# A change to a kernel

A Trainium2 kernel in raw Bass. Each change is traced through the code before it is run; then its result is given, and at the end why.

## The inputs

From the reference program:

~~~python
kernel_name = 'mk_macaron_d1_jaxref_r8_1d2403'
_drawn_inputs = setup_inputs
def setup_inputs(seed: int=0):
    np.random.seed(seed)
    _w = jnp.asarray
    def _L0_attn_setup():
        import jax, jax.numpy as jnp
        import numpy as np
        FP32_EPS = 1.1920929e-07
        def rms_norm(x):
            return x * jax.lax.rsqrt(jnp.mean(x * x, axis=-1, keepdims=True) + FP32_EPS)
        key = jax.random.key(seed)
        k1, k2, k3, k4 = jax.random.split(key, 4)
        n_embd, n_qkv = (128, 128)
        B, T = (4, 1024)
        def casted_init(k, out_f, in_f):
            s = 3.0 ** 0.5 * in_f ** (-0.5)
            return jax.random.uniform(k, (out_f, in_f), jnp.float32, -s, s)
        return {'x': jax.random.normal(k1, (B, T, n_embd), jnp.float32), 'w_qkv': casted_init(k2, 3 * n_qkv, n_embd), 'w_swiglu': casted_init(k3, 2 * n_embd, n_qkv), 'w_out': casted_init(k4, n_embd, n_embd)}
    _L0_attn_in = _L0_attn_setup()
    def _L0_ffn_setup():
        import jax, jax.numpy as jnp
        import numpy as np
        B, S, D, F, E, NS, K = (2, 128, 128, 512, 8, 8, 2)
        FS = F // NS
        key = jax.random.key(seed)
        ks = jax.random.split(key, 8)
        scale = 0.02
        return {'hidden_states': jax.random.normal(ks[0], (B, S, D), jnp.float32), 'gate_W': jax.random.normal(ks[1], (E, D), jnp.float32) * scale, 'w1_e': jax.random.normal(ks[2], (E, D, F), jnp.float32) * scale, 'w3_e': jax.random.normal(ks[3], (E, D, F), jnp.float32) * scale, 'w2_e': jax.random.normal(ks[4], (E, F, D), jnp.float32) * scale, 'w1_s': jax.random.normal(ks[5], (NS, D, FS), jnp.float32) * scale, 'w3_s': jax.random.normal(ks[6], (NS, D, FS), jnp.float32) * scale, 'w2_s': jax.random.normal(ks[7], (NS, FS, D), jnp.float32) * scale}
    _L0_ffn_in = _L0_ffn_setup()
    _d = {'L0_attn_x': _L0_attn_in['x'], 'L0_attn_w_qkv': _L0_attn_in['w_qkv'], 'L0_attn_w_swiglu': _L0_attn_in['w_swiglu'], 'L0_attn_w_out': _L0_attn_in['w_out'], 'L0_ffn_gate_W': _L0_ffn_in['gate_W'], 'L0_ffn_w1_e': _L0_ffn_in['w1_e'], 'L0_ffn_w3_e': _L0_ffn_in['w3_e'], 'L0_ffn_w2_e': _L0_ffn_in['w2_e'], 'L0_ffn_w1_s': _L0_ffn_in['w1_s'], 'L0_ffn_w3_s': _L0_ffn_in['w3_s'], 'L0_ffn_w2_s': _L0_ffn_in['w2_s']}
    _x0 = _d['L0_attn_x']
    _d['L0_attn_x'] = jax.random.normal(jax.random.fold_in(jax.random.key(seed), 1), (16, 256, 128), dtype=_x0.dtype)
    del _x0
    return _d
def setup_inputs(seed=0):
    import zlib
    import numpy as np
    out = dict(_drawn_inputs(seed))
    spreads = {}
    factors = {'L0_attn_w_qkv': 5.879,
     'L0_attn_w_swiglu': 5.195,
     'L0_attn_w_out': 5.105,
     'L0_ffn_gate_W': 8.0,
     'L0_ffn_w1_e': 8.0,
     'L0_ffn_w3_e': 8.0,
     'L0_ffn_w2_e': 8.0,
     'L0_ffn_w1_s': 8.0,
     'L0_ffn_w3_s': 8.0,
     'L0_ffn_w2_s': 8.0}
    for name, (base, spread) in spreads.items():
        noise = np.random.default_rng([zlib.crc32(name.encode()), seed]).standard_normal(out[name].shape)
        drawn = base * np.exp(spread * noise) if base else spread * noise
        out[name] = jnp.asarray(drawn.astype(out[name].dtype))
    for name, factor in factors.items():
        out[name] = (out[name] * factor).astype(out[name].dtype)
    return out
~~~

## The kernel

This version passes the check below. Parts that the changes do not touch are left out, as marked.

~~~python
import concourse.bass as bass
from concourse import mybir
from contextlib import ExitStack
P = 128
D = 128
NT = 4096
TILES = NT // P
E = 8
TOPK = 2
F = 512
FT = F // P
CH = 4
CHUNKS = TILES // CH
# ... lines 14 to 26 stand in the diff
ROW = D + TOPK
LN_EPS = 1e-5
# ... lines 29 to 31 left out
WCOLS = 1024
WPARTS = E * F // WCOLS
# ... lines 34 to 41 left out
FRONT = [7, 6]
# ... lines 43 to 54 left out
LN_STEPS = {}
# ... lines 56 to 58 left out
POOL_END = BATCHES + max(lag for _, lag in POOL_STAGES)
POOL_AHEAD = sum(len(chunks) for k, chunks in LN_STEPS.items() if k < POOL_END)
LN_AHEAD = sum(len(chunks) for chunks in LN_STEPS.values())
TURNED_STEP = {20: (0, 1), 21: (2,), 22: (3,), 23: (4,), 24: (5,)}
# ... lines 63 to 68 left out
i32 = mybir.dt.int32
ALU = mybir.AluOpType
ACT = mybir.ActivationFunctionType
X_AXIS = mybir.AxisListType.X
class Step:
    def __init__(self, r, u, unroll, first):
        self.r, self.u, self.unroll, self.first = r, u, unroll, first
        self.i = r * unroll + u
    @classmethod
    def of(cls, i, unroll):
        return cls(i // unroll, i % unroll, unroll, i)
    def past(self, n):
        return self.first >= n or not isinstance(self.r, int)
    def over(self, n):
        return self.r * (self.unroll // n) + self.u // n
def pipelined(eng, stages, count, unroll, guard=2, at=None, straight=False):
    deepest = max(d for _, d in stages)
    head = count if straight else -(-(deepest + guard) // unroll) * unroll
    def static(k):
        if at and k in at:
            at[k]()
        for stage, d in stages:
            i = k - d
            if 0 <= i < count:
                stage(Step.of(i, unroll))
    for k in range(min(head, count)):
        static(k)
    if count > head:
        with eng.Fori(0, (count - head) // unroll) as r:
            for u in range(unroll):
                for stage, d in stages:
                    k = head + u - d
                    stage(Step(r + k // unroll, k % unroll, unroll, k))
    for k in range(count, count + deepest):
        static(k)
class Chain:
    def __init__(self, eng, sem):
        self.eng, self.sem, self.n = eng, sem, 0
    def then(self, instruction):
        instruction.then_inc(self.sem, 1)
        self.n += 1
        self.eng.wait_ge(self.sem, self.n)
def macaron(nc, x, w_qkvT, w_swigluT, w_outT, gateT, w1_e, w3_e, w2_e, w1_s, w3_s, w2_s, out):
    ctx = ExitStack()
    with ctx:
        def sb(name, shape, dt=fp32):
            return ctx.enter_context(nc.sbuf_tensor(name, shape, dt))
        def ps(name, shape, dt=fp32):
            return ctx.enter_context(nc.psum_tensor(name, shape, dt))
        def sem(name):
            return ctx.enter_context(nc.semaphore(name))
        tokens = nc.dram_tensor("tokens", [NT, ROW], fp32, kind="Internal").ap()
# ... lines 121 to 130 left out
        X = sb("X", [P, TILES, D])
        W13H = sb("W13H", [P, 2, E * F], fp32r)
        memory = overlaid([("W13", [P, 2, E * F], fp32)], [("YF", [P, TOPK, TILES, D], fp32)],
                          [("W13L", [P, 2, E * F], fp32r)])
        W13, W13L, YF = memory["W13"], memory["W13L"], memory["YF"]
        W2 = sb("W2", [P, E * FT * D])
        W13SH = sb("W13SH", [P, 2, F], fp32r)
        memory = overlaid([("W13S", [P, 2, F], fp32)], [("W13SL", [P, 2, F], fp32r)])
# ... lines 139 to 144 left out
        ident = sb("ident", [P, P])
        ones = sb("ones", [P, P])
        upto = sb("upto", [P, P])
        before = sb("before", [P, P], bf16)
# ... lines 149 to 155 stand in the diff
        minus_half = sb("minus_half", [P, 3 * TB])
        rms_eps = sb("rms_eps", [P, 2, TB])
# ... lines 158 to 161 left out
        row_a = sb("row_a", [P, TILES])
        row_b = sb("row_b", [P, TILES])
# ... lines 164 to 183 stand in the diff
        at_stats = sb("at_stats", [P, 2, TB, 6])
# ... lines 185 to 191 left out
        qk_ss = sb("qk_ss", [P, 2, 2, TB])
        memory = overlaid(
# ... lines 194 to 200 stand in the diff
        prob = memory["prob"]
        cand = memory["cand"]
        onehot = [memory[f"onehot{k}"] for k in range(TOPK)]
# ... lines 204 to 216 stand in the diff
        memory = overlaid(
            [("Y", [P, 4, TOPK, TB, D], fp32), ("XNT", [P, NT], fp32)],
            [("hs", [P, 2, FT, CH * P], fp32),
             ("at_place", [P, DEEP, BATCH, P], bf16),
             ("in_tile", [P, DEEP, BATCH, TILES_R], bf16),
# ... lines 222 to 226 left out
        silu = memory["silu"]
# ... lines 228 to 230 left out
        memory = overlaid(
            [("xn", [P, 2, TB, D], fp32),
# ... lines 233 to 239 left out
             ("ya", [P, 2, TB, D], fp32),
             ("yT", [P, 2, TB * P], fp32),
# ... lines 242 to 248 stand in the diff
        sq = memory["sq"]
        wkv = memory["wkv"]
# ... lines 251 to 257 left out
        ag = memory["ag"]
        ha = memory["ha"]
# ... lines 260 to 265 stand in the diff
        psT = ps("psT", [P, 512])
        psY = ps("psY", [P, 512])
        x_in = [sem(f"x_in{c}") for c in range(CHUNKS)]
        small_in = sem("small_in")
        experts_in = sem("experts_in")
# ... lines 271 to 278 stand in the diff
        ln_stat = sem("ln_stat")
        ln_scaled = sem("ln_scaled")
# ... lines 281 to 294 left out
        w_off_done = sem("w_off_done")
# ... lines 296 to 302 left out
        g_full = sem("g_full")
        u_full = sem("u_full")
        silu_done = sem("silu_done")
        h_done = sem("h_done")
        sh_full = sem("sh_full")
        sh_added = sem("sh_added")
        rows_in = [sem(f"rows_in{p}") for p in range(RING)]
        xT_psum = sem("xT_psum")
        xT_done = sem("xT_done")
        xT_link = sem("xT_link")
# ... lines 313 to 320 stand in the diff
        y_sent = [sem(f"y_sent{p}") for p in range(2)]
        y_in = [sem(f"y_in{p}") for p in range(4)]
# ... lines 323 to 359 left out
        last_y = [psY, psT]
        block = ctx.enter_context(nc.Block())
        CONSTS = 13
        SHARED = CHUNKS * FT
        front = [chunks * FT for chunks in FRONT]
        def shared_at(l, k):
# ... lines 366 to 374 stand in the diff
            return 16 * (GT * whole - (GT - LAST) * short)
        def wait_apart(eng, semaphore, value):
            if isinstance(value, int):
# ... lines 378 to 388 left out
        def _(sp):
# ... lines 390 to 399 left out
            for l in range(2):
# ... lines 401 to 406 left out
                for p in range(2):
                    sp.wait_ge(y_sent[p], sent(l, p, GROUPS // 2))
# ... lines 409 to 433 left out
        def _(pool):
            one = Chain(pool, const_link)
            pool.memset(ones[:, :], 1.0).then_inc(consts, 1)
# ... lines 437 to 445 left out
            pool.affine_select(out=ident[:, :], in_=ident[:, :], compare_op=ALU.not_equal, fill=1.0,
                               base=0, pattern=[[-1, P]], channel_multiplier=1).then_inc(consts, 1)
            pool.affine_select(out=upto[:, :], in_=upto[:, :], compare_op=ALU.is_ge, fill=0.0,
                               base=0, pattern=[[1, P]], channel_multiplier=-1).then_inc(consts, 1)
            pool.affine_select(out=before[:, :], in_=before[:, :], compare_op=ALU.is_gt, fill=0.0,
                               base=0, pattern=[[1, P]], channel_multiplier=-1).then_inc(consts, 1)
            pool.iota(own_row[:, :], pattern=[[P, TILES_R]], base=TOPK * NT + 1, channel_multiplier=1,
                      allow_small_or_imprecise_dtypes=True).then_inc(consts, 1)
            pool.iota(column[:, :], pattern=[[1, P]], base=0, channel_multiplier=0,
                      allow_small_or_imprecise_dtypes=True).then_inc(consts, 1)
            pool.iota(partition[:, :], pattern=[[0, 1]], base=0, channel_multiplier=1,
# ... lines 457 to 463 stand in the diff
                pool.wait_ge(ln_stat, s.i + (l * CHUNKS + 1))
                pool.tensor_tensor(ln_rstd[:, s.u, :], ln_var[:, s.u, :], minus_half[:, 0:CH], ALU.pow)\
                    .then_inc(ln_scaled, 1)
            def add_routed(s):
                xs = X[:, bass.ds(s.i * TB, TB), :]
                pool.wait_ge(y_in[s.u % 4], 16 * TOPK * (s.over(4) + 1))
                if s.first == 0:
                    pool.wait_ge(sh_added, FRONT[0])
                if s.first == FRONT[0] * CH // TB:
                    pool.wait_ge(sh_added, CHUNKS)
                pool.tensor_tensor(xs, xs, Y[:, s.u % 4, 0, :, :], ALU.add).then_inc(add_link, 1)
                wait_apart(pool, add_link, s.i + 1)
                pool.tensor_tensor(xs, xs, Y[:, s.u % 4, 1, :, :], ALU.add).then_inc(routed_added, 1)
            for l in range(2):
# ... lines 478 to 486 left out
                for c in range(CHUNKS + LOW_LAG[l]):
# ... lines 488 to 491 left out
                    if c >= LOW_LAG[l]:
                        low_xnT(Step.of(c - LOW_LAG[l], 2))
                if l == 0:
# ... lines 495 to 501 stand in the diff
                pool.wait_ge(table_done, l + 1)
                pool.wait_ge(u_full, shared_at(l, RING * FT - 1) + 1)
                def fetch_row(g, t):
                    if t == 0 and g >= RING:
# ... lines 506 to 514 stand in the diff
                        pool.wait_ge(y_sent[g % 2], sent(l, g % 2, GROUPS // 2 - 1))
                    if last and t < LAST - 1:
                        pool.wait_ge(y_part, (LAST - 1) * l + t + 1)
                    elif last or t == 0:
                        pool.wait_ge(y_done, GROUPS * l + g + 1)
                    tile = g * GT + t
                    pool.indirect_dma_start(
                        results, bass.IndirectOffsetOnAxis(ap=target[:, tile:tile + 1], axis=0),
                        yout[:, g % 2, t, :], None).then_inc(y_sent[g % 2], 16)
# ... lines 524 to 533 left out
                def mean_square(s):
# ... lines 535 to 544 left out
                    pool.tensor_tensor(at_eps[:, u, :, :], at_ms[:, u, 2, :].unsqueeze(1).to_broadcast([P, 2, TB]),
                                       rms_eps[:, :, :], ALU.mult).then_inc(rms_terms, 1)
                def residual(s):
                    wait_apart(pool, xn_ready, s.i + 1)
                    xs = X[:, bass.ds(s.i * TB, TB), :]
                    pool.tensor_tensor(xs, xs, xn[:, s.u % 2, :, :], ALU.add).then_inc(xres_done, 1)
# ... lines 551 to 561 left out
                if l == 0:
# ... lines 563 to 569 left out
                    pipelined(pool, [(stages[n], d) for n, d in POOL_STAGES], BATCHES, 4, straight=True,
                              at={k: scale_ahead(chunks) for k, chunks in LN_STEPS.items() if k < POOL_END})
        @block.vector
        def _(dve):
            dve.wait_ge(consts, CONSTS)
            route = Chain(dve, route_link)
            def wide(ap, shape):
                return ap.unsqueeze(2).to_broadcast(shape)
            TE = [P, TILES, E]
            ET = [P, E, TILES]
            def stats(l, s):
# ... lines 581 to 584 left out
                base = 2 * CHUNKS * l
# ... lines 586 to 588 left out
                dve.wait_ge(ln_link, base + 2 * s.i + 1)
# ... lines 590 to 592 left out
                dve.wait_ge(ln_link, base + 2 * s.i + 2)
# ... lines 594 to 602 left out
            for l in range(2):
                def gated(hidden, s, turn):
                    dve.wait_ge(silu_done, turn + 1)
                    dve.wait_ge(u_full, turn + 1)
                    dve.tensor_tensor(hidden, silu[:, s.u % 2, :], psU[:, s.u % 2, :], ALU.mult).then_inc(h_done, 1)
                def gated_shared(s):
                    if s.past(2 * FT) and s.u % FT == 0:
                        dve.wait_ge(sh_full, s.over(FT) + (CHUNKS * l - 1))
# ... lines 611 to 613 left out
                def add_shared(c):
                    dve.wait_ge(sh_full, c + (CHUNKS * l + 1))
                    xs = X[:, c * CH:(c + 1) * CH, :].rearrange("p t d -> p (t d)")
                    dve.scalar_tensor_tensor(xs, psH[:, c % 2, :], 0.25 / NS, xs, ALU.mult, ALU.add)\
                       .then_inc(sh_added, 1)
# ... lines 619 to 651 left out
                dve.tensor_reduce(second[:, :], logit[:, :, :], X_AXIS, ALU.max).then_inc(second_found, 1)
# ... lines 653 to 659 left out
                dve.tensor_copy(chosen_rows[:, :], base[:, :]).then_inc(picked, 1)
                dve.wait_ge(expd, l + 1)
                route.then(dve.tensor_reduce(row_a[:, :], prob[:, :, :], X_AXIS, ALU.add))
                route.then(dve.reciprocal(row_b[:, :], row_a[:, :]))
                dve.tensor_scalar(XN[:, :, D], row_b[:, :], 0.25, None, ALU.mult)
                dve.scalar_tensor_tensor(XN[:, :, D + 1], row_b[:, :], 0.25, second_exp[:, :], ALU.mult, ALU.mult)\
                   .then_inc(gates_done, 1)
                shared_steps(1)
# ... lines 668 to 681 stand in the diff
                                                        ALU.add, ALU.add))
                    route.then(dve.tensor_tensor_scan(cum[:, :, :].rearrange(flat), not_first[:, :, :].rearrange(flat),
                                                      chosen[:, :, :].rearrange(flat), 0.0,
                                                      ALU.mult, ALU.add))
# ... lines 686 to 696 left out
                def batch(b):
                    at = slice(b * BATCH, (b + 1) * BATCH)
# ... lines 699 to 703 left out
                    cmp3 = [P, BATCH, TILES_R]
                    dve.tensor_tensor(in_tile[:, b % DEEP, :, :], column[:, 0:TILES_R].unsqueeze(1).to_broadcast(cmp3),
                                      wide(pos_part[:, 1, at], cmp3), ALU.is_equal).then_inc(tile_made, 1)
                    for m in range(BATCH):
                        i = dve.tensor_scalar(at_place[:, b % DEEP, m, :], column[:, :],
# ... lines 709 to 719 stand in the diff
                    place, rest = psT[:, 0:TILES_R], psT[:, TILES_R:2 * TILES_R]
                    first, spare = is_choice[:, 0, :], is_choice[:, 0, :]
                    other = is_choice[:, 1, :]
                    route.then(dve.tensor_copy(spare, place))
                    route.then(dve.scalar_tensor_tensor(found[:, :], rest, float(P), spare, ALU.mult, ALU.add))
# ... lines 725 to 735 left out
                    dve.tensor_scalar(first, other, -1.0, 1.0, ALU.mult, ALU.add).then_inc(choices_made, 1)
                slots_of()
                def copy_xT(s):
                    if s.u % GT:
                        return
                    g, par = s.over(GT), s.u // GT
# ... lines 742 to 754 stand in the diff
                       .then_inc(xT_done, 1)
                taken = 0
                for k in range(SHARED):
                    if k == front[l] + 6 % FT:
                        copy_xT(Step.of(0, 2 * GT))
# ... lines 760 to 767 left out
                def gated_routed(s):
# ... lines 769 to 777 stand in the diff
                def copy_y_last(par, t):
# ... lines 779 to 785 stand in the diff
                        return
                    if s.u % GT != GT - 1:
                        return
                    g, par = s.over(GT), s.u // GT
# ... lines 790 to 797 stand in the diff
                    added = [0]
                    def add_half():
                        c, k = halves[added[0]]
                        if k == 0:
                            dve.wait_ge(yf_in[c], 16 * TOPK)
                        elif k > 0:
                            dve.wait_ge(last_link, (added[0] + 1) // 2)
                        if c >= FRONT[1] and (k == TOPK - 1 or c < CHUNKS - 1):
                            dve.wait_ge(sh_added, CHUNKS + c + 1)
# ... lines 807 to 809 left out
                        i.then_inc(last_link if k < TOPK - 1 else last_added, 1)
                    def add_sums(n):
# ... lines 812 to 814 left out
                        dve.tensor_tensor(xs, xs, last_y[n % 2][:, :], ALU.add).then_inc(last_added_sums, 1)
# ... lines 816 to 873 left out
                def scale_q(s):
                    dve.wait_ge(y_link, s.i * 2 + 1)
                    dve.scalar_tensor_tensor(ysc[:, s.u, :, :], tq[:, s.u, :, :], 1.0, rec[:, s.u, :, :],
                                             ALU.add, ALU.mult).then_inc(y_link, 1)
# ... lines 878 to 910 left out
                pipelined(dve, [(stages[n], d) for n, d in DVE_STAGES], BATCHES, 2, straight=True,
                          at={k: ln_ahead(chunks) for k, chunks in LN_STEPS.items()})
        @block.scalar
        def _(act):
            act.wait_ge(consts, CONSTS)
            for l in range(2):
# ... lines 917 to 925 left out
                def high_xnT(s):
                    act.wait_ge(logits_done, s.i + (CHUNKS * l + 1))
                    chunk = bass.ds(s.i * CH * P, CH * P)
                    act.activation(XNTH[:, chunk], XNT[:, chunk], ACT.Copy).then_inc(xnT_high, 1)
                if l == 0:
                    act.wait_ge(small_in, 64)
                    act.activation(W13SH[:, :, :], W13S[:, :, :], ACT.Copy).then_inc(ws_high, 1)
                def silu_of(s, turn):
                    act.wait_ge(g_full, turn + 1)
                    if turn >= 2:
                        act.wait_ge(h_done, turn - 1)
                    act.activation(silu[:, s.u % 2, :], psG[:, s.u % 2, :], ACT.Silu).then_inc(silu_done, 1)
# ... lines 938 to 962 left out
                else:
                    high = 0
# ... lines 965 to 982 left out
                for k in range(taken + 1, SHARED):
                    if k < front[l]:
                        silu_shared(k)
# ... lines 986 to 1005 stand in the diff
                    continue
                def copy_anT(s):
# ... lines 1008 to 1010 left out
                    act.activation(anT[:, s.u % 2, :], psT[:, 0:TB * P], ACT.Copy).then_inc(anT_done, 1)
# ... lines 1012 to 1038 left out
                def copy_yT(s):
# ... lines 1040 to 1042 left out
                    act.activation(yT[:, s.u % 2, :], psT[:, TB * P:2 * TB * P], ACT.Copy).then_inc(yT_done, 1)
                def tanh_g(s):
                    act.wait_ge(uv_psum, s.i + 1)
                    act.activation(tg[:, s.u % 2, :], psU[:, 1, 256:512], ACT.Tanh, scale=0.5).then_inc(tg_done, 1)
                stages = {"copy_yT": copy_yT, "tanh_g": tanh_g, "weights": weights, "copy_anT": copy_anT,
                          "squares": squares, "denominator": denominator}
                def copy_turned(c):
                    act.wait_ge(xnT_psum, CHUNKS + c + 1)
                    act.activation(XNT[:, c * CH * P:(c + 1) * CH * P], psG[:, c % 2, :], ACT.Copy).then_inc(xnT_done, 1)
# ... lines 1052 to 1064 left out
                pipelined(act, [(stages[n], d) for n, d in ACT_STAGES], BATCHES, 4, straight=True,
                          at={k: ahead(k) for k in range(act_end)})
# ... lines 1067 to 1069 left out
        def _(pe):
            pe.wait_ge(consts, CONSTS)
            pe.wait_ge(small_in, 64)
            def product(out, a_high, a_low, b_high, b_low):
                pe.matmul(out, a_high, b_high, start=True, stop=False)
                pe.matmul(out, a_high, b_low, start=False, stop=False)
# ... lines 1076 to 1084 stand in the diff
                    f = s.u % FT
                    if l == 0 and s.i == 0:
                        pe.wait_ge(ws_split, 1)
                    if f == 0:
                        pe.wait_ge(xnT_split, s.over(FT) + (CHUNKS * l + 1))
                    chunk = bass.ds(s.over(FT) * CH * P, CH * P)
                    tile = slice(f * P, (f + 1) * P)
                    turn = shared_at(l, s.i)
                    if s.past(2):
                        pe.wait_ge(silu_done, turn - 1)
                    product(psG[:, s.u % 2, :], W13SH[:, 0, tile], W13SL[:, 0, tile], XNTH[:, chunk], XNTL[:, chunk])\
                        .then_inc(g_full, 1)
                    if s.past(2):
                        pe.wait_ge(h_done, turn - 1)
                    product(psU[:, s.u % 2, :], W13SH[:, 1, tile], W13SL[:, 1, tile], XNTH[:, chunk], XNTL[:, chunk])\
                        .then_inc(u_full, 1)
# ... lines 1101 to 1125 left out
                def out_shared(s):
                    if s.u % FT:
                        return
                    c, par = s.over(FT), s.u // FT
                    pe.wait_ge(h_done, shared_at(l, s.i) + FT)
                    if s.past(2 * FT):
                        pe.wait_ge(sh_added, c + (CHUNKS * l - 1))
# ... lines 1133 to 1142 left out
                def batch(b):
                    pe.wait_ge(place_made, BATCHES_P * l + b + 1)
                    pe.wait_ge(pair_made, BATCHES_P * l + b + 1)
                    for m in range(BATCH):
                        i = pe.matmul(psT[:, 0:2 * TILES_R], at_place[:, b % DEEP, m, :],
                                      pair[:, b % DEEP, m, :, :].rearrange("p a j -> p (a j)"),
                                      start=(b + m == 0), stop=(b == BATCHES_P - 1 and m == BATCH - 1))
                    i.then_inc(batch_used, 1)
                def transpose_rows(s):
# ... lines 1152 to 1160 stand in the diff
                    for _ in range(PLAN[l].get(k - PLAN_LAG, 0)):
                        batch(batches)
                        batches += 1
                    if k < front[l]:
                        in_shared(Step.of(k, 2 * FT))
# ... lines 1166 to 1171 left out
                pe.wait_ge(w_off_done, l + 1)
                pe.wait_ge(experts_in, 48)
# ... lines 1174 to 1225 stand in the diff
                        pe.wait_ge(y_done, 2 * GROUPS)
                    if n >= 2:
                        pe.wait_ge(last_added_sums, n - 1)
                    chunk = slice(PE_CHUNKS[n] * CH, (PE_CHUNKS[n] + 1) * CH)
# ... lines 1230 to 1266 left out
                def cumulate(s):
# ... lines 1268 to 1270 left out
                    part = [wkv[:, s.u, t, :, :].rearrange("p a d -> p (a d)") for t in range(TB)]
# ... lines 1272 to 1329 left out
                pipelined(pe, [(stages[n], d) for n, d in PE_STAGES], BATCHES, 2, straight=True,
                          at={k: ahead(k) for k in TURNED_STEP})
# ... lines 1332 to 1362 left out
~~~

## The check

Each version is built for the chip and then run in the instruction-level simulator with its race detector on. The run must end, and the outputs must be finite and agree with the reference within bounds. A version can fail by a data race, a semaphore race, a deadlock, NaN or inf, wrong values, a read of memory that it has not written, or a refusal by the build. The simulator fills memory that was never written with NaN and refuses most reads of bytes that still belong to an earlier tile.

## Change 1, to the kernel above

~~~diff
--- before.py
+++ after.py
@@ -14,13 +14,16 @@
 SEQ = 256
 BATCHES = NT // SEQ
 TB = SEQ // P
-TILES_R = TOPK * NT // P + E
+PT = 2
+PAIR = PT * P
+PAIRS = TOPK * NT // PAIR + E - 1
+RUN = PT * PAIRS
+TILES_R = RUN
 GT = 4
-GROUPS = TILES_R // GT
-RUN = TOPK * NT // P + E - 1
+GROUPS = -(-RUN // GT)
 LAST = RUN - GT * (GROUPS - 1)
 RING = 3
-SEND_LAG = RING + 1
+SEND_LAG = RING + 2
 BATCH = 4
 DEEP = 4
 BATCHES_P = TOPK * TILES // BATCH
@@ -149,7 +152,7 @@
         ones16 = sb("ones16", [P, P], bf16)
         rev_e = sb("rev_e", [P, E])
         not_first = sb("not_first", [P, E, TILES])
-        tile_no = sb("tile_no", [P, TILES_R])
+        pair_no = sb("pair_no", [P, PAIRS])
         own_row = sb("own_row", [P, TILES_R])
         column = sb("column", [P, P], bf16)
         partition = sb("partition", [P, 1])
@@ -164,20 +167,20 @@
         second = sb("second", [P, TILES])
         second_exp = sb("second_exp", [P, TILES])
         chosen_rows = sb("chosen_rows", [P, E], bf16)
-        tile_bits = sb("tile_bits", [P, 2, E], i32)
-        ntile = sb("ntile", [P, E])
+        pair_bits = sb("pair_bits", [P, 2, E], i32)
+        npair = sb("npair", [P, E])
         tend = sb("tend", [P, E])
         tstart = sb("tstart", [P, E])
         base = sb("base", [P, E])
-        tile_e = sb("tile_e", [P, TILES_R])
-        w_off = sb("w_off", [P, TILES_R], i32)
+        pair_e = sb("pair_e", [P, PAIRS])
+        w_off = sb("w_off", [P, PAIRS], i32)
         posf = sb("posf", [P, TOPK, TILES])
         pos = sb("pos", [P, TOPK, TILES], i32)
         pos_bits = sb("pos_bits", [P, 2, TOPK, TILES], i32)
         pos_part = sb("pos_part", [P, 2, TOPK * TILES])
         is_choice = sb("is_choice", [P, TOPK, TILES_R])
         gate_parts = sb("gate_parts", [P, 2, GT, TOPK])
-        gate = sb("gate", [P, 2, GT])
+        gate = sb("gate", [P, RING, GT])
         found = sb("found", [P, TILES_R])
         source = sb("source", [P, TILES_R], i32)
         target = sb("target", [P, TILES_R], i32)
@@ -194,7 +197,7 @@
             [("xTH", [P, 2, GT, P], fp32r), ("xTL", [P, 2, GT, P], fp32r)],
             [(name, [P, TILES, E], fp32) for name in ("logit", "prob", "cand", "onehot0", "onehot1", "pick")] +
             [(name, [P, E, TILES], fp32) for name in ("chosen", "cum")] +
-            [("tile_cmp", [P, TILES_R, E], fp32)])
+            [("pair_cmp", [P, PAIRS, E], fp32)])
         xTH = memory["xTH"]
         xTL = memory["xTL"]
         logit = memory["logit"]
@@ -204,13 +207,11 @@
         pick = memory["pick"]
         chosen = memory["chosen"]
         cum = memory["cum"]
-        tile_cmp = memory["tile_cmp"]
+        pair_cmp = memory["pair_cmp"]
         memory = overlaid(
-            [("hr", [P, 2, F], fp32),
-             ("hT", [P, 2, FT, P], fp32),
+            [("hT", [P, 2, FT, PAIR], fp32),
              ("yout", [P, 2, GT, D], fp32)],
             [("XN", [P, TILES, ROW], fp32)])
-        hr = memory["hr"]
         hT = memory["hT"]
         yout = memory["yout"]
         XN = memory["XN"]
@@ -242,7 +243,13 @@
              ("tg", [P, 2, TB * P], fp32),
              ("ag", [P, 2, TB * P], fp32),
              ("ha", [P, 2, TB * P], fp32)],
-            [("rows", [P, RING, GT, ROW], fp32)],
+            [("rows", [P, RING, GT, ROW], fp32),
+             ("gap", [P, 4 * CH * P - RING * GT * ROW], fp32),
+             ("w_low1", [P, 2, F], fp32r),
+             ("last_chunks", [P, (CHUNKS - 6) * CH * P], fp32),
+             ("w_high0", [P, 2, F], fp32r),
+             ("w_low0", [P, 2, F], fp32r),
+             ("w_high1", [P, 2, F], fp32r)],
             [("XNTL", [P, NT], fp32r), ("XNTH", [P, NT], fp32r)])
         xn = memory["xn"]
         anT = memory["anT"]
@@ -260,6 +267,8 @@
         XNTH = memory["XNTH"]
         XNTL = memory["XNTL"]
         rows = memory["rows"]
+        w_high = [memory[f"w_high{n}"] for n in range(2)]
+        w_low = [memory[f"w_low{n}"] for n in range(2)]
         psG = ps("psG", [P, 2, 512])
         psU = ps("psU", [P, 2, 512])
         psH = ps("psH", [P, 2, 512])
@@ -271,8 +280,9 @@
         attn_in = sem("attn_in")
         ws_high = sem("ws_high")
         ws_split = sem("ws_split")
-        w_high = sem("w_high")
+        high_made = sem("high_made")
         w_split = sem("w_split")
+        pair_weights = sem("pair_weights")
         consts = sem("consts")
         const_link = sem("const_link")
         ln_link = sem("ln_link")
@@ -313,8 +323,6 @@
         table_link = sem("table_link")
         choices_made = sem("choices_made")
         gate_link = sem("gate_link")
-        hT_psum = sem("hT_psum")
-        hT_done = sem("hT_done")
         y_psum = sem("y_psum")
         y_done = sem("y_done")
         y_part = sem("y_part")
@@ -366,9 +374,11 @@
             return l * (SHARED + RUN) + (k if k < front[l] else RUN + k)
         first_routed = [l * (SHARED + RUN) + front[l] for l in range(2)]
         def fetched(l, g):
-            whole = l * GROUPS // RING + g // RING + 1
-            short = (l if g % RING == (GROUPS - 1) % RING else 0) + (1 if g == GROUPS - 1 else 0)
-            return 16 * (GT * whole - (GT - LAST) * short)
+            turn = l * GROUPS + g
+            short = sum(1 for n in range(turn % RING, turn + 1, RING) if n % GROUPS == GROUPS - 1)
+            return 16 * (GT * (turn // RING + 1) - (GT - LAST) * short)
+        def slot(l, g):
+            return (l * GROUPS + g) % RING
         def sent(l, par, groups):
             whole = l * GROUPS // 2 + groups
             short = 0 if par != (GROUPS - 1) % 2 else l + (1 if groups == GROUPS // 2 else 0)
@@ -457,7 +467,7 @@
                       allow_small_or_imprecise_dtypes=True).then_inc(consts, 1)
             pool.iota(rev_e[:, :], pattern=[[-1, E]], base=E, channel_multiplier=0,
                       allow_small_or_imprecise_dtypes=True).then_inc(consts, 1)
-            pool.iota(tile_no[:, :], pattern=[[1, TILES_R]], base=0, channel_multiplier=0,
+            pool.iota(pair_no[:, :], pattern=[[1, PAIRS]], base=0, channel_multiplier=0,
                       allow_small_or_imprecise_dtypes=True).then_inc(consts, 1)
             pool.wait_ge(consts, CONSTS)
             def scale_ln(l, s):
@@ -495,7 +505,7 @@
                     pool.wait_ge(place_made, BATCHES_P)
                     for j in range(2 * WPARTS):
                         w, cols = j % 2, bass.ds(j // 2 * WCOLS, WCOLS)
-                        pool.wait_ge(w_high, j + 1)
+                        pool.wait_ge(high_made, j + 1)
                         pool.tensor_tensor(W13L[:, w, cols], W13[:, w, cols],
                                            W13H[:, w, cols].bitcast(fp32), ALU.subtract).then_inc(w_split, 1)
                 pool.wait_ge(tokens_out, 16 * CHUNKS * (l + 1))
@@ -506,9 +516,9 @@
                         pool.wait_ge(xT_done, GROUPS * l + g - RING + 1)
                     tile = g * GT + t
                     pool.indirect_dma_start(
-                        rows[:, g % RING, t, :], None, tokens,
+                        rows[:, slot(l, g), t, :], None, tokens,
                         bass.IndirectOffsetOnAxis(ap=source[:, tile:tile + 1], axis=0))\
-                        .then_inc(rows_in[g % RING], 16)
+                        .then_inc(rows_in[slot(l, g)], 16)
                 def send_result(g, t):
                     last = g == GROUPS - 1
                     if last and t == 0:
@@ -668,14 +678,14 @@
                 def slots_of():
                     flat = "p e i -> p (e i)"
                     dve.wait_ge(ranked, l + 1)
-                    route.then(dve.tensor_scalar(tile_bits[:, 0, :], psY[:, E:2 * E], float(P - 1), None, ALU.add))
-                    route.then(dve.tensor_scalar(tile_bits[:, 1, :], tile_bits[:, 0, :], P.bit_length() - 1, None,
+                    route.then(dve.tensor_scalar(pair_bits[:, 0, :], psY[:, E:2 * E], float(PAIR - 1), None, ALU.add))
+                    route.then(dve.tensor_scalar(pair_bits[:, 1, :], pair_bits[:, 0, :], PAIR.bit_length() - 1, None,
                                                  ALU.logical_shift_right))
-                    route.then(dve.tensor_copy(ntile[:, :], tile_bits[:, 1, :]))
-                    route.then(dve.tensor_tensor_scan(tend[:, :], ones[:, 0:E], ntile[:, :], 0.0,
+                    route.then(dve.tensor_copy(npair[:, :], pair_bits[:, 1, :]))
+                    route.then(dve.tensor_tensor_scan(tend[:, :], ones[:, 0:E], npair[:, :], 0.0,
                                                       ALU.mult, ALU.add))
-                    route.then(dve.tensor_tensor(tstart[:, :], tend[:, :], ntile[:, :], ALU.subtract))
-                    dve.scalar_tensor_tensor(base[:, :], tstart[:, :], float(P), psY[:, 0:E], ALU.mult, ALU.add)\
+                    route.then(dve.tensor_tensor(tstart[:, :], tend[:, :], npair[:, :], ALU.subtract))
+                    dve.scalar_tensor_tensor(base[:, :], tstart[:, :], float(PAIR), psY[:, 0:E], ALU.mult, ALU.add)\
                        .then_inc(ranks_read, 1)
                     dve.wait_ge(ranks_read, l + 1)
                     route.then(dve.scalar_tensor_tensor(chosen[:, :, 0], base[:, :], -1.0, chosen[:, :, 0],
@@ -709,11 +719,11 @@
                                               pos_part[:, 0, b * BATCH + m:b * BATCH + m + 1], None, ALU.is_equal)
                     i.then_inc(place_made, 1)
                 def experts():
-                    cmp3 = [P, TILES_R, E]
-                    route.then(dve.tensor_tensor(tile_cmp[:, :, :], wide(tile_no[:, :], cmp3),
+                    cmp3 = [P, PAIRS, E]
+                    route.then(dve.tensor_tensor(pair_cmp[:, :, :], wide(pair_no[:, :], cmp3),
                                                  tend[:, :].unsqueeze(1).to_broadcast(cmp3), ALU.is_ge))
-                    route.then(dve.tensor_reduce(tile_e[:, :], tile_cmp[:, :, :], X_AXIS, ALU.add))
-                    dve.tensor_scalar(w_off[:, :], tile_e[:, :], float(E - 1), float(F),
+                    route.then(dve.tensor_reduce(pair_e[:, :], pair_cmp[:, :, :], X_AXIS, ALU.add))
+                    dve.tensor_scalar(w_off[:, :], pair_e[:, :], float(E - 1), float(F),
                                       ALU.min, ALU.mult).then_inc(w_off_done, 1)
                 def table():
                     dve.wait_ge(batch_used, BATCHES_P * (l + 1))
@@ -742,13 +752,13 @@
                     dve.wait_ge(xT_psum, g + (GROUPS * l + 1))
                     dve.wait_ge(choices_made, l + 1)
                     n = min(GT, RUN - g * GT)
-                    dve.tensor_tensor(gate_parts[:, par, 0:n, :], rows[:, g % RING, 0:n, D:ROW],
+                    dve.tensor_tensor(gate_parts[:, par, 0:n, :], rows[:, slot(l, g), 0:n, D:ROW],
                                       is_choice[:, :, g * GT:g * GT + n].rearrange("p a t -> p t a"),
                                       ALU.mult).then_inc(gate_link, 1)
                     flat = "p t c -> p (t c)"
                     dve.tensor_copy(xTH[:, par, :, :].rearrange(flat), psT[:, :]).then_inc(xT_link, 1)
                     dve.wait_ge(gate_link, g + (GROUPS * l + 1))
-                    dve.tensor_reduce(gate[:, par, 0:n], gate_parts[:, par, 0:n, :], X_AXIS, ALU.add)
+                    dve.tensor_reduce(gate[:, g % RING, 0:n], gate_parts[:, par, 0:n, :], X_AXIS, ALU.add)
                     dve.wait_ge(xT_link, g + (GROUPS * l + 1))
                     dve.tensor_tensor(xTL[:, par, :, :].rearrange(flat), psT[:, :],
                                       xTH[:, par, :, :].rearrange(flat).bitcast(fp32), ALU.subtract)\
@@ -769,9 +779,9 @@
                     turn = s.i + first_routed[l]
                     dve.wait_ge(silu_done, turn + 1)
                     dve.wait_ge(u_full, turn + 1)
-                    dve.scalar_tensor_tensor(hr[:, s.u % 2, :], silu[:, s.u % 2, :],
-                                             gate[:, s.over(GT) % 2, s.u % GT:s.u % GT + 1],
-                                             psU[:, s.u % 2, :], ALU.mult, ALU.mult).then_inc(h_done, 1)
+                    half = bass.ds(s.u % PT * (FT // PT), FT // PT)
+                    dve.tensor_tensor(hT[:, s.u // PT % 2, half, :].rearrange("p f c -> p (f c)"), silu[:, s.u % 2, :],
+                                      psU[:, s.u % 2, :], ALU.mult).then_inc(h_done, 1)
                 def copy_xT_later(s):
                     if s.i > 0:
                         copy_xT(s)
@@ -779,7 +789,8 @@
                     dve.wait_ge(y_psum, RUN * (l + 1) - LAST + t + 1)
                     if t == 0:
                         dve.wait_ge(y_sent[par], sent(l, par, GROUPS // 2 - 1))
-                    return dve.tensor_copy(yout[:, par, t, :], last_y[t % 2][:, t * D:(t + 1) * D])
+                    return dve.tensor_scalar(yout[:, par, t, :], last_y[t % 2][:, t * D:(t + 1) * D],
+                                             gate[:, (GROUPS - 1) % RING, t:t + 1], None, ALU.mult)
                 def copy_y(s):
                     if s.i >= RUN - LAST:
                         copy_y_last(s.u // GT, s.u % GT).then_inc(y_done if s.i == RUN - 1 else y_part, 1)
@@ -790,8 +801,9 @@
                     dve.wait_ge(y_psum, s.i + (RUN * l + 1))
                     if s.past(2 * GT):
                         dve.wait_ge(y_sent[par], sent(l, par, s.over(2 * GT)))
-                    dve.tensor_copy(yout[:, par, :, :].rearrange("p t d -> p (t d)"), psY[:, :]).then_inc(y_done, 1)
-                pipelined(dve, [(gated_routed, 2), (copy_y, 4), (copy_xT_later, 0)], RUN, 2 * GT,
+                    dve.tensor_tensor(yout[:, par, :, :], psY[:, :].rearrange("p (t d) -> p t d", t=GT),
+                                      wide(gate[:, g % RING, :], [P, GT, D]), ALU.mult).then_inc(y_done, 1)
+                pipelined(dve, [(gated_routed, 4), (copy_y, 6), (copy_xT_later, 0)], RUN, 2 * GT,
                           straight=True)
                 if l == 1:
                     halves = [(c, k) for c in DVE_CHUNKS for k in range(TOPK)]
@@ -986,20 +998,34 @@
                     part = k - taken - 1
                     if l == 0 and part < 2 * WPARTS:
                         cols = bass.ds(part // 2 * WCOLS, WCOLS)
-                        act.activation(W13H[:, part % 2, cols], W13[:, part % 2, cols], ACT.Copy).then_inc(w_high, 1)
+                        act.activation(W13H[:, part % 2, cols], W13[:, part % 2, cols], ACT.Copy).then_inc(high_made, 1)
                     for _ in range(PLAN[l].get(k - 1, 0)):
                         pairs(batches)
                         batches += 1
-                def copy_hT(s):
-                    act.wait_ge(hT_psum, s.i + (RUN * l + 1))
-                    act.activation(hT[:, s.u % 2, :, :].rearrange("p j c -> p (j c)"), psH[:, s.u % 2, :],
-                                   ACT.Copy).then_inc(hT_done, 1)
-                def silu_routed(s):
-                    act.wait_ge(g_full, s.i + (first_routed[l] + 1))
-                    if s.i < 2:
-                        act.wait_ge(h_done, s.i + (first_routed[l] - 1))
-                    act.activation(silu[:, s.u % 2, :], psG[:, s.u % 2, :], ACT.Silu).then_inc(silu_done, 1)
-                pipelined(act, [(silu_routed, 0), (copy_hT, 1)], RUN, 2, straight=True)
+                def weights_of(p, part):
+                    if p >= PAIRS:
+                        return
+                    if part == 0 and p < PT:
+                        act.wait_ge(u_full, shared_at(l, (4 + 2 * p) * FT - 1) + 1)
+                    elif part == 0:
+                        act.wait_ge(u_full, first_routed[l] + PT * (p - 1))
+                    if p not in entries:
+                        entries[p] = act.value_load(w_off[0:1, p:p + 1], min_val=0, max_val=(E - 1) * F)
+                    kept, used = ((W13H, w_high), (W13L, w_low))[part]
+                    act.activation(used[p % 2][:, :, :], kept[:, :, bass.ds(entries[p], F)], ACT.Copy)\
+                       .then_inc(pair_weights, 1)
+                entries = {}
+                act.wait_ge(w_off_done, l + 1)
+                act.wait_ge(w_split, 2 * WPARTS)
+                for p in range(PT):
+                    weights_of(p, 0)
+                    weights_of(p, 1)
+                for k in range(RUN):
+                    silu_of(Step.of(k, 2), first_routed[l] + k)
+                    if k % PT == 1:
+                        weights_of(k // PT + PT, 0)
+                    elif k > 0:
+                        weights_of(k // PT - 1 + PT, 1)
                 for k in range(front[l], SHARED):
                     silu_shared(k)
                 if l == 1:
@@ -1076,9 +1102,9 @@
                 return pe.matmul(out, a_low, b_high, start=False, stop=True)
             entries = {}
             def table_entry(l, s):
-                key = (l, s.first, isinstance(s.r, int))
+                key = (l, s.i // PT)
                 if key not in entries:
-                    entries[key] = pe.value_load(w_off[0:1, bass.ds(s.i, 1)], min_val=0, max_val=(E - 1) * F)
+                    entries[key] = pe.value_load(w_off[0:1, s.i // PT:s.i // PT + 1], min_val=0, max_val=(E - 1) * F)
                 return entries[key]
             for l in range(2):
                 def in_shared(s):
@@ -1152,9 +1178,9 @@
                     if s.u % GT:
                         return
                     g, par = s.over(GT), s.u // GT
-                    pe.wait_ge(rows_in[g % RING], fetched(l, g))
+                    pe.wait_ge(rows_in[slot(l, g)], fetched(l, g))
                     for t in range(min(GT, RUN - g * GT)):
-                        i = pe.transpose(psT[:, t * P:(t + 1) * P], rows[:, g % RING, t, 0:D], ident[:, :])
+                        i = pe.transpose(psT[:, t * P:(t + 1) * P], rows[:, slot(l, g), t, 0:D], ident[:, :])
                     i.then_inc(xT_psum, 1)
                 batches = 0
                 for k in range(taken, SHARED + 1):
@@ -1174,52 +1200,38 @@
                 pe.wait_ge(w_split, 2 * WPARTS)
                 pe.wait_ge(ranks_read, l + 1)
                 def in_routed(s):
-                    par = s.u // GT
-                    high, low = xTH[:, par, s.u % GT, :], xTL[:, par, s.u % GT, :]
-                    cols = bass.ds(table_entry(l, s), F)
+                    par, turn = s.u // GT, s.i + first_routed[l]
+                    flat = "p t c -> p (t c)"
+                    tokens_of = bass.ds(s.u % GT // PT * PT, PT)
+                    high, low = xTH[:, par, tokens_of, :].rearrange(flat), xTL[:, par, tokens_of, :].rearrange(flat)
                     if s.u % GT == 0:
                         pe.wait_ge(xT_done, s.over(GT) + (GROUPS * l + 1))
-                    if s.i < 2:
-                        pe.wait_ge(silu_done, s.i + (first_routed[l] - 1))
-                    product(psG[:, s.u % 2, :], high, low, W13H[:, 0, cols], W13L[:, 0, cols]).then_inc(g_full, 1)
-                    if s.i < 2:
-                        pe.wait_ge(h_done, s.i + (first_routed[l] - 1))
-                    product(psU[:, s.u % 2, :], high, low, W13H[:, 1, cols], W13L[:, 1, cols]).then_inc(u_full, 1)
+                    if s.u % PT == 0:
+                        pe.wait_ge(pair_weights, PT * (PAIRS * l + s.i // PT + 1))
+                    for out, w, used, full in ((psG, 0, silu_done, g_full), (psU, 1, h_done, u_full)):
+                        pe.wait_ge(used, turn - 1)
+                        for j in range(FT // PT):
+                            f = s.u % PT * (FT // PT) + j
+                            cols, n = slice(f * P, (f + 1) * P), s.u // PT % 2
+                            i = product(out[:, s.u % 2, j * PAIR:(j + 1) * PAIR], w_high[n][:, w, cols],
+                                        w_low[n][:, w, cols], high, low)
+                        i.then_inc(full, 1)
                 def transpose_later(s):
                     if s.i > 0:
                         transpose_rows(s)
-                def transpose_h(s):
-                    pe.wait_ge(h_done, s.i + (first_routed[l] + 1))
-                    for f in range(FT):
-                        i = pe.transpose(psH[:, s.u % 2, f * P:(f + 1) * P], hr[:, s.u % 2, f * P:(f + 1) * P],
-                                         ident[:, :])
-                    i.then_inc(hT_psum, 1)
                 def out_routed(s):
                     at = table_entry(l, s)
-                    pe.wait_ge(hT_done, s.i + (RUN * l + 1))
+                    if s.u % PT == 0:
+                        pe.wait_ge(h_done, s.i + (first_routed[l] + PT))
                     if s.u % GT == 0 and s.past(GT):
                         pe.wait_ge(y_done, s.over(GT) + GROUPS * l)
                     t = s.u % GT
-                    into = psY
-                    if s.i >= RUN - LAST:
-                        into = last_y[t % 2]
-                        if t >= 2:
-                            pe.wait_ge(y_part, (LAST - 1) * l + t - 1)
+                    into = last_y[t % 2] if s.i >= RUN - LAST else psY
                     for f in range(FT):
-                        i = pe.matmul(into[:, t * D:(t + 1) * D], hT[:, s.u % 2, f, :],
+                        i = pe.matmul(into[:, t * D:(t + 1) * D], hT[:, s.u // PT % 2, f, s.u % PT * P:(s.u % PT + 1) * P],
                                       W2[:, bass.ds(at + f * D, D)], start=(f == 0), stop=(f == FT - 1))
                     i.then_inc(y_psum, 1)
-                def last_read():
-                    pe.wait_ge(sh_added, CHUNKS * l + FRONT[l])
-                def look_up(s):
-                    at = table_entry(l, s)
-                    for half in range(2):
-                        pe.lower_ap(W13H[:, half, bass.ds(at, F)])
-                        pe.lower_ap(W13L[:, half, bass.ds(at, F)])
-                    for f in range(FT):
-                        pe.lower_ap(W2[:, bass.ds(at + f * D, D)])
-                pipelined(pe, [(in_routed, 2), (look_up, 1), (transpose_h, 3), (out_routed, 4), (transpose_later, 0)],
-                          RUN, 2 * GT, at={3: last_read}, straight=True)
+                pipelined(pe, [(in_routed, 4), (out_routed, 6), (transpose_later, 0)], RUN, 2 * GT, straight=True)
                 def sum_results(n):
                     pe.wait_ge(yf_in[PE_CHUNKS[n]], 16 * TOPK)
                     if n == 0:
~~~

### Trace

1. Hunks, in order.
- Constants: PAIR=256, PAIRS=8192/256+7=39, RUN=TILES_R=78, GROUPS=20, LAST=78−76=2, SEND_LAG=5.
- `tile_no`, `tile_e` and `tile_cmp` become `pair_no`, `pair_e` and `pair_cmp` (39 wide); `gate` gets RING slots; `hr` goes; `hT` is [P,2,4,256].
- The `rows` overlay gains `w_low1`, `w_high0`, `w_low0`, `w_high1` over XNTL/XNTH.
- Semaphores: `w_high` renamed `high_made`, `pair_weights` added, `hT_psum` and `hT_done` removed.
- `fetched` and `slot` number the ring across both layers; Pool iota, wait and fetch follow.
- DVE: bases rounded to 256, `gated_routed` writes `hT`, gate applied in `copy_y`, lags 4 and 6.
- ACT: `weights_of` copies expert weights; `silu_of` serves routed steps.
- PE: one table entry per pair, weights stationary, `transpose_h`, `last_read`, `look_up` and the `y_part` wait removed, lags 4 and 6.

2. Space. `hT` holds 2048 floats, equal to old `hr` plus old `hT`. The new overlay member ends at 7168 floats, under the 8192 of XNTL+XNTH. Widths 72→78 add some hundreds of bytes; `pair_cmp` drops 1056 bytes and three tables 396. `psT[:, 0:156]` fits a bank and `column[:, 0:78]` fits 128. The size of `results` is left out.

3. Overlay, in floats, packed in listed order (`overlaid` is left out). rows 0–1560, gap to 2048, `w_low1` 2048–3072 (XNTL chunks 4,5), `last_chunks` 3072–4096, `w_high0` 4096–5120 (XNTH 0,1), `w_low0` 5120–6144 (XNTH 2,3), `w_high1` 6144–7168 (XNTH 4,5). Can ACT overwrite a chunk PE still reads? p=0 waits `u_full` ≥ shared_at(l,15)+1, so chunks 0–3 are consumed; p=1 waits shared_at(l,23)+1, chunks 0–5. Both indices lie below front (28, 24). The Trainium skill, "PSUM — Partial Sum Buffer", states that matmuls complete in program order, so the psG reads are covered as well. Chunks 6 and 7, needed after the routed phase, sit at 3072–4096 and 7168–8192 and no copy touches them.

4. Weight ring. ACT order: (0,0),(0,1),(1,0),(1,1), then k=1 gives (2,0), k=2 (2,1), k=73 (38,0), k=74 (38,1); k≥75 returns at p≥39. That is 78 increments per layer. PE waits `2*(39l+p+1)`: 2 for p=0, 78 for p=38, 80 for the first pair of l=1. Reuse for p=2 waits `first_routed+2`, the end of step 1, last reader of slot 0; p=20 waits +38, step 37, last of pair 18. Part 1 issues behind that wait. Circular wait? (2,1) follows silu of step 2, whose matmuls need only pair 1. `w_split` ≥ 8 orders W13H and W13L before the first copy, and `w_off_done` precedes `value_load`.

5. Operands of the copy. Source and destination are both fp32r in SBUF, the source at a register offset bounded by 3584+512=4096 columns. ACT already writes fp32r; a read of fp32r without `bitcast(fp32)` is new. On whether ACT accepts it, the Trainium skill does not say; no printed line refuses it, and it stays an open risk.

6. `in_routed`. Step 0 uses f=0,1, step 1 f=2,3, both with tokens tiles 0–1; steps 2,3 take tiles 2–3 and weight slot 1. Stationary is 128 columns, moving 256. Two groups share a bank: does the second `start=True` spoil the first? It clears bits only, and the j=0 group has ended with `stop=True` before j=1 begins. Bank reuse waits `silu_done` and `h_done` ≥ turn−1, the readers of turn−2. Front and RUN are even, so slots alternate across both seams. Step 76,77 read xT tiles 0–1, the two that group 19 fills.

7. `hT`. DVE step 2p writes slot p%2 after `u_full` ≥ turn+1. Is pair p−2 still being read? PE issues `out_routed(2p−3)` at k=2p+3 and `in_routed(2p)` at k=2p+4, so that `u_full` increment follows the reads. `out_routed(2p)` waits `h_done` ≥ first+2p+2, both halves written; for step 76 that is first+78, the last routed count. Layout matches: `hT[:, n, f, tile]` is K=128 hidden rows by 128 tokens against `W2` at e·512+f·128. XN under `hT` is released by `tokens_out`, waited on Pool before any fetch.

8. psT and xT. `transpose_later(4g)` follows `in_routed(4g−4)` in the same tick, which waits `xT_done` of group g−1; psT is free. Readers of xTH[par] from group g−2 are issued at k=4g−4…4g−1 minus nothing further, all before the transpose whose `xT_psum` releases `copy_xT(g)`.

9. `gate`. Written at DVE k=4g, read at k=4g+9. Group g+2 writes another slot at 4g+8; group g+3 rewrites at 4g+12 after `xT_psum`, whose transpose follows `out_routed(4g+4)` and its wait `y_done` ≥ g+1. The read waits `y_psum`, downstream of `xT_done`, which is raised by a later instruction of the in-order DVE queue. Group 19 writes slot 1, columns 0:2, and `copy_y_last` reads `(GROUPS−1)%RING`=1, t=0,1. Each new DVE instruction has one PSUM input. Scaling rows of y by the gate equals scaling h, since W2 is linear.

10. Removed waits. `last_read` guarded psH for `transpose_h`; the routed phase no longer writes psH, and `out_shared` has its own `sh_added` wait. The `y_part` wait applied at t≥2, which LAST=2 never reaches: step 76 writes psY after `y_done` ≥ 19+20l, step 77 writes psT after `xT_done` of group 19 was met at k=80.

11. Counts. `fetched`: turn 0 gives 64; turn 19 is slot 1, seven groups, one short, 16·(28−2)=416; turn 20 is slot 2, 448; turn 22 gives 16·(32−2)=480; turn 39 is slot 0, 16·(56−2)=864. Refill waits `xT_done` ≥ 20l+g−2, group g−3, the same slot. `sent`: GROUPS is even, the short group has parity 1. `y_part` rises once per layer and Pool waits l+1.

12. Deadlock through Pool. The fetch/send loop is left out. With lag 5, fetch(g) needs DVE k=4g−12 and send(g−5) needs k=4g−11. `copy_y(g)` at 4g+9 needs send(g−2), paired with fetch(g+3), which needs only `copy_xT(g)` at 4g. No cycle forms from the printed waits.

13. Routing. Σ⌈count/256⌉ ≤ 39, so positions stay below 9984 and tile numbers below 78, exact in bf16; `w_off` is indexed by pair on both ACT and PE.

14. Weighing. No printed line gives a race, a miscount or a cycle. The riskiest new access is ACT's write of the weight slots over XNTL/XNTH, closed by `act.wait_ge(u_full, shared_at(l, (4 + 2 * p) * FT - 1) + 1)` and, for reuse, the `PT * (p - 1)` wait. The leading residual risk is a build refusal of the fp32r read in step 5. The version is expected to pass.

Verdict before the run: it passes the check (chance of passing: 70 in 100).

### Result

The version passed the check.

## Why change 1 passed

A near version failed with a data race:

~~~text
RaceCondition: Single-core race (core 0)
READ(gate) without proper synchronization with prior op WRITE(gate) which is DVE instruction #282, but this READ is only synchronized with DVE instructions through #281.
Prior Instruction I-2194 : DVE TensorReduce wait:S[gate_link]>=3 out=[dt.float32@gate_set:[[8, 128], [1, 4]]] in=[dt.float32@gate_parts_set:[[16, 128], [2, 4], [1, 2]]] op=AluOpType.add axis=AxisListType.X 
Current Instruction I-2201 : DVE TensorTensor wait:S[y_psum]>=4 out=[dt.float32@yout_set:[[1024, 128], [1, 512]]] in=[dt.float32@psY_set:[[512, 128], [1, 512]], dt.float32@gate_set:[[8, 128], [1, 4], [0, 128]]] op=AluOpType.mult  update:S[y_done]++1
~~~

From that version to this one:

~~~diff
--- before.py
+++ after.py
@@ -181,5 +181,5 @@
         is_choice = sb("is_choice", [P, TOPK, TILES_R])
         gate_parts = sb("gate_parts", [P, 2, GT, TOPK])
-        gate = sb("gate", [P, 2, GT])
+        gate = sb("gate", [P, RING, GT])
         found = sb("found", [P, TILES_R])
         source = sb("source", [P, TILES_R], i32)
@@ -759,5 +759,5 @@
                     dve.tensor_copy(xTH[:, par, :, :].rearrange(flat), psT[:, :]).then_inc(xT_link, 1)
                     dve.wait_ge(gate_link, g + (GROUPS * l + 1))
-                    dve.tensor_reduce(gate[:, par, 0:n], gate_parts[:, par, 0:n, :], X_AXIS, ALU.add)
+                    dve.tensor_reduce(gate[:, g % RING, 0:n], gate_parts[:, par, 0:n, :], X_AXIS, ALU.add)
                     dve.wait_ge(xT_link, g + (GROUPS * l + 1))
                     dve.tensor_tensor(xTL[:, par, :, :].rearrange(flat), psT[:, :],
@@ -791,5 +791,5 @@
                         dve.wait_ge(y_sent[par], sent(l, par, GROUPS // 2 - 1))
                     return dve.tensor_scalar(yout[:, par, t, :], last_y[t % 2][:, t * D:(t + 1) * D],
-                                             gate[:, par, t:t + 1], None, ALU.mult)
+                                             gate[:, (GROUPS - 1) % RING, t:t + 1], None, ALU.mult)
                 def copy_y(s):
                     if s.i >= RUN - LAST:
@@ -803,5 +803,5 @@
                         dve.wait_ge(y_sent[par], sent(l, par, s.over(2 * GT)))
                     dve.tensor_tensor(yout[:, par, :, :], psY[:, :].rearrange("p (t d) -> p t d", t=GT),
-                                      wide(gate[:, par, :], [P, GT, D]), ALU.mult).then_inc(y_done, 1)
+                                      wide(gate[:, g % RING, :], [P, GT, D]), ALU.mult).then_inc(y_done, 1)
                 pipelined(dve, [(gated_routed, 4), (copy_y, 6), (copy_xT_later, 0)], RUN, 2 * GT,
                           straight=True)
~~~

The closest call is `gate`. The change moves its reader to `copy_y` at lag 6. `copy_xT` writes group g at DVE tick 4g and `copy_y` reads it at tick 4g+9. The `tensor_reduce` into `gate` raises no semaphore; here the order comes from waits on increments of later DVE instructions, such as `xT_done` through PE.

With the two slots of the near version (`gate[:, par, ...]`), group 2 rewrites slot 0 at tick 8 and group 0 reads it at tick 9. The message names this pair: I-2194 waits `gate_link>=3` (g=2), and I-2201 waits `y_psum>=4` (step 3, g=0). That count comes from `out_routed(3)` at PE tick 9, which follows `in_routed(4)` and its wait for `xT_done` of group 1 only. An added wait would still hand group 0 the gates of group 2 (not run).

`gate[:, g % RING, ...]` with `RING = 3` separates the two. The last writer of the slot is then group g itself, and its `xT_done` precedes `y_psum`. Group g+3 rewrites at tick 4g+12, behind `xT_psum`. That transpose follows `pe.wait_ge(y_done, s.over(GT) + GROUPS * l)` at PE tick 4g+10.

The slot count comes from the code. The need for synchronization on this same-engine read-after-write comes from the message. The Trainium skill, "VectorE: DVE Perf Modes", also measures stale reads between consecutive unsynchronised DVE ops. It adds that one intervening DVE op removes them, and two stand between this pair, so that measurement does not cover it directly.

On a chip. No chip run of this version is shown, and a pass in the simulator leaves that open.

The trace in hindsight. Step 9 decided it: write at 4g, read at 4g+9, group g+2 in another slot at 4g+8, rewrite at 4g+12 behind `y_done`.

No step fails a recount against the printed lines. In step 2, `pair_no`, `pair_e` and `w_off` shrink from 72 to 39 columns, 132 bytes each, which gives the 396 stated.

Step 14 named the weight overlay as the riskiest access, while the near version broke at `gate`.

The result settles step 5: the build accepts the fp32r read on ACT. Step 3 rested on the left-out `overlaid`, step 12 on the left-out fetch and send loop, and step 4's `w_split` ≥ 8 on `WPARTS`=4, which is printed.

To carry over. When a change moves the reader of a small ring buffer to a later pipeline stage, count the ticks from the write to the new read against the rewrite period of the slot. Then find the semaphore chain that orders both the read and the next rewrite, even on one engine.
